# A change to a kernel

A Trainium2 kernel in raw Bass. Each change is traced through the code before it is run; then its result is given, and at the end why.

## The inputs

From the reference program:

~~~python
kernel_name = 'mk_rec_standalone_d1_rec_r8_160dc5'
~~~

The reference program's inputs, by name, type and shape:

~~~text
r_items: int32 [512, 50]
r_inputs: int32 [512, 50]
r_alias_inputs: int32 [512, 50]
L0_rec_item_features: float32 [12501, 128]
L0_rec_adj_row: int32 [150000]
L0_rec_adj_col: int32 [150000]
L0_rec_adj_val: float32 [150000]
L0_rec_emb: float32 [12501, 128]
L0_rec_w_1: float32 [256, 128]
L0_rec_w_2: float32 [128, 1]
L0_rec_glu1_w: float32 [128, 128]
L0_rec_glu1_b: float32 [128]
L0_rec_glu2_w: float32 [128, 128]
~~~

## The kernel

This version passes the check below. Parts that the changes do not touch are left out, as marked.

~~~python
from contextlib import ExitStack
import concourse.bass as bass
from concourse import mybir
ALU = mybir.AluOpType
ACT = mybir.ActivationFunctionType
AX_X = mybir.AxisListType.X
F32 = mybir.dt.float32
BF16 = mybir.dt.bfloat16
I32 = mybir.dt.int32
P = 128
W_K = 12.0
EPS = 1e-12
LAYERS = 2
def ge(eng, sem, value):
    if isinstance(value, int) and value <= 0:
        return
    eng.wait_ge(sem, value)
def recommender_program(nc, items, inputs, alias, features, adj_row, adj_col, adj_val, emb,
                        w_1, w_2, glu1_w, glu1_b, glu2_w, out):
    B, L = items.shape
    N, D = emb.shape
    E = adj_row.shape[0]
    BT = B // P
    BUCKET = 256
    NB = -(-N // BUCKET)
    ROWS = NB * BUCKET
# ... lines 27 to 40 stand in the diff
    REM = N - (NS - 1) * 512
    TW = -(-NT // 3)
    with ExitStack() as ctx:
        def sb(name, shape, dt=F32):
# ... lines 45 to 51 stand in the diff
        big = sb("big", [P, ROWS])
        ring = sb("ring", [P, 2 * L * D])
        at = [0]
        def carve(base, words, dt=F32):
            v = base[:, at[0]:at[0] + words]
            at[0] += words
            return v if dt == F32 else v.bitcast(dt)
        e_row = carve(big, ECOLS, I32)
# ... lines 60 to 80 stand in the diff
        xT = carve(big, 2 * LG * P).rearrange("p (s n) -> p s n", s=2)
        ysum = carve(big, 2 * LG * P).rearrange("p (s n) -> p s n", s=2)
        nh2 = carve(big, 2 * LG * P).rearrange("p (s n) -> p s n", s=2)
        dmask = carve(big, 2 * LG * P).rearrange("p (s l n) -> p s l n", s=2, l=LG)
        hsT = carve(big, P)
        bias2 = carve(big, P)
        beta = carve(big, L)
        sess = carve(big, 4 * D).rearrange("p (s d) -> p s d", s=4)
        selT = carve(big, P)
        junk = carve(big, D)
# ... lines 91 to 129 stand in the diff
        it_f = sb("it_f", [P, BT, L])
        it_n = sb("it_n", [P, BT, L])
        al_f = sb("al_f", [P, BT, L])
        mask = sb("mask", [P, BT, L])
# ... lines 134 to 137 left out
        sidi = sb("sidi", [P, L, BT], I32)
# ... lines 139 to 152 left out
        bank = [ctx.enter_context(nc.psum_tensor(f"bank{i}", [P, 512], F32)) for i in range(8)]
        def octv(b):
            return bank[b][:, 0:NB * C].rearrange("p (b t) -> p b t", t=C)
        s_edge = sem("s_edge")
        s_sess = sem("s_sess")
        s_wts = sem("s_wts")
        s_cst = sem("s_cst")
        s_gate = sem("s_gate")
# ... lines 161 to 178 stand in the diff
        s_S = sem("s_S")
        s_mm = sem("s_mm")
        s_acc = sem("s_acc")
        s_t1 = sem("s_t1")
# ... lines 183 to 228 left out
        assert NB % GRP == 0
        emb_full = N // P
        emb_rest = N - emb_full * P
        tab = [t.rearrange("(g p) d -> p g d", p=P) for t in (table1, combined)]
# ... lines 233 to 239 stand in the diff
            for n, (dst, src) in enumerate(((e_row, adj_row), (e_col, adj_col), (e_val, adj_val))):
                sp.dma_start(dst[:, 0:COLS], src[0:COLS * P].rearrange("(p t) -> p t", t=COLS)).then_inc(s_edge, 16)
# ... lines 242 to 253 stand in the diff
                a, b = 2 * GRP * r, 2 * GRP * (r + 1)
                sp.dma_start(tab[0][:, a:b, :], big_rows[:, a:b, :]).then_inc(s_t1w, 16)
            sp.wait_ge(s_t1w, 16 * (NB // GRP))
            sp.dma_start(big_rows[:, 0:emb_full, :],
                         emb[0:emb_full * P, :].rearrange("(g p) d -> p g d", p=P)).then_inc(s_eld, 16)
            sp.wait_ge(s_fz, 1)
            sp.dma_start(big_rows[0:emb_rest, emb_full, :], emb[emb_full * P:N, :]).then_inc(s_eld, 16)
            sp.wait_ge(s_fz, 2)
            sp.dma_start(feat_rows[0:emb_rest, emb_full, :], features[emb_full * P:N, :]).then_inc(s_fld, 16)
            sp.dma_start(feat_rows[:, 0:emb_full, :],
                         features[0:emb_full * P, :].rearrange("(g p) d -> p g d", p=P)).then_inc(s_fld, 16)
            for r in range(NB // GRP):
                sp.wait_ge(s_cmb, GRP * (r + 1))
                a, b = 2 * GRP * r, 2 * GRP * (r + 1)
                sp.dma_start(tab[1][:, a:b, :], big_rows[:, a:b, :]).then_inc(s_cw, 16)
            for bt in range(BT):
                for q in range(-(-NS // 2)):
                    m = (-(-NS // 2)) * bt + q
                    sp.wait_ge(s_sca, m + 1)
                    if 2 * q + 1 < NS:
                        sp.wait_ge(s_scv, (NS // 2) * bt + q + 1)
                    a, b = 1024 * q, min(1024 * q + 1024, N)
                    sp.dma_start(out[bt * P:(bt + 1) * P, a:b], ostage[:, m % 4, 0:b - a]).then_inc(s_out[m % 4], 16)
            total = (-(-NS // 2)) * BT
            for i in range(4):
                sp.wait_ge(s_out[i], 16 * ((total - i + 3) // 4))
        @block.gpsimd
        def _(pool):
            pool.memset(acc[:, :], 0.0).then_inc(s_cst, 1)
            pool.memset(gate[:, :], 0.0).then_inc(s_gate, 1)
# ... lines 284 to 293 stand in the diff
            pool.iota(iota_l[:, :], [[1, L]], base=0, channel_multiplier=0,
# ... lines 295 to 301 stand in the diff
                               pattern=[[1, P]], channel_multiplier=-1).then_inc(s_cst, 1)
            def opened(n, waits):
                pool.wait_ge(s_gate, n + 1)
# ... lines 305 to 323 stand in the diff
                    pool.indirect_dma_start(msg[:, s, :], None, source,
                                            bass.IndirectOffsetOnAxis(cring[:, s:s + 1], 0)).then_inc(s_g[s], 16)
            for layer, source in enumerate((emb, table1)):
                if layer:
                    pool.wait_ge(s_t1w, 16 * (NB // GRP))
                for c in range(2):
                    gather_step(layer, source, c, c)
                with pool.Fori(1, NST // 2) as i:
                    for h in range(2):
                        gather_step(layer, source, 2 * i + h, h)
            pool.wait_ge(s_cw, 16 * (NB // GRP))
            pool.wait_ge(s_sid, 1)
            for bt in range(BT):
# ... lines 337 to 339 left out
                for l in range(L):
                    pool.indirect_dma_start(seq[:, half, l, :], None, combined,
                                            bass.IndirectOffsetOnAxis(sidi[:, l, bt:bt + 1], 0)
                                            ).then_inc(s_sq[half * NG + l // LG], 16)
        @block.scalar
        def _(act):
            for dst, src in ((it_i, items), (al_i, alias), (in_i, inputs)):
                act.dma_start(dst[:, :, :], src.rearrange("(b p) l -> p b l", p=P)).then_inc(s_sess, 16)
            act.dma_start(w1a[:, :], w_1[0:D, :]).then_inc(s_wts, 16)
            act.dma_start(w1b[:, :], w_1[D:2 * D, :]).then_inc(s_wts, 16)
            act.dma_start(w2c[:, :], w_2).then_inc(s_wts, 16)
            act.dma_start(g1[:, :], glu1_w).then_inc(s_wts, 16)
# ... lines 352 to 367 stand in the diff
            for g in range(NB):
                act.wait_ge(s_g2r, g + 1)
                for q in range(2):
                    ge(act, s_ssq, 2 * g + q - 1)
                    act.activation(sqj[:, q, :], acc[:, (2 * g + q) * D:(2 * g + q + 1) * D], ACT.Square,
                                   scale=1.0 / (LAYERS + 1), accum_out=ssq[:, 2 * g + q:2 * g + q + 1]).then_inc(s_ssq, 1)
# ... lines 374 to 376 left out
            for g in range(NB):
                ge(act, s_gnT, g - 1)
                for q in range(2):
                    last = act.activation(gnr[:, g % 2, q, :], acc[:, (2 * g + q) * D:(2 * g + q + 1) * D], ACT.Copy,
                                          scale=ginv2[:, 2 * g + q:2 * g + q + 1])
                last.then_inc(s_gn, 1)
            for bt in range(BT):
                for k in range(NG):
# ... lines 385 to 387 left out
                    act.copy(xT[:, m % 2, 0:w * P], bank[m % 2][:, 0:w * P]).then_inc(s_xc, 1)
# ... lines 389 to 391 left out
                    for j in range(w):
                        l = LG * k + j
                        last = act.activation(nh1[:, l * P:(l + 1) * P], bank[2 + m % 2][:, j * P:(j + 1) * P],
                                              ACT.Tanh, bias=posb[:, L - 1 - l:L - l])
                    last.then_inc(s_th, 1)
                act.wait_ge(s_x, NG * (bt + 1))
                act.copy(hsT[:, :], bank[4][:, 0:P]).then_inc(s_hsc, 1)
# ... lines 399 to 406 left out
                for n in range(0, NS, 2):
# ... lines 408 to 411 left out
                        act.wait_ge(s_out[m % 4], 16 * (m // 4))
                    act.copy(ostage[:, m % 4, 0:w], bank[5][:, 0:w]).then_inc(s_sca, 1)
        @block.vector
        def _(dve):
# ... lines 416 to 422 stand in the diff
                ins.then_inc(s_v, 1)
                dve.wait_ge(s_v, chain[0])
            dve.wait_ge(s_edge, 96)
# ... lines 426 to 459 stand in the diff
            link(dve.tensor_scalar(it_n[:, :, :], it_f[:, :, :], 0.0, float(N), ALU.is_lt, ALU.mult))
            link(dve.tensor_tensor(it_f[:, :, :], it_f[:, :, :], it_n[:, :, :], ALU.add))
            link(dve.tensor_scalar(it_n[:, :, :], it_f[:, :, :], 0.0, float(N - 1), ALU.max, ALU.min))
            link(dve.tensor_scalar(mask[:, :, :], in_i[:, :, :], 0.0, None, ALU.not_equal))
            link(dve.tensor_reduce(mcnt[:, :], mask[:, :, :], AX_X, ALU.add))
# ... lines 465 to 551 stand in the diff
                        dve.tensor_copy(big[:, 2 * D * g:2 * D * (g + 1)], bank[6][:, 0:2 * D]).then_inc(s_t1v, 1)
                    dve.wait_ge(s_t1w, 16 * (NB // GRP))
                    dve.memset(big_rows[:, emb_full, :], 0.0).then_inc(s_fz, 1)
            dve.memset(feat_rows[:, emb_full, :], 0.0).then_inc(s_fz, 1)
            dve.wait_ge(s_eld, 32)
            for g in range(NB):
                cols = slice(2 * D * g, 2 * D * (g + 1))
                dve.wait_ge(s_t2, g + 1)
                dve.tensor_tensor(acc[:, cols], bank[5 + g % 2][:, 0:2 * D], big[:, cols], ALU.add).then_inc(s_g2r, 1)
# ... lines 561 to 563 left out
                dve.scalar_tensor_tensor(big[:, cols], acc[:, cols], 1.0 / (LAYERS + 1), ring[:, cols],
                                         ALU.mult, ALU.add).then_inc(s_cmb, 1)
# ... lines 566 to 570 left out
            dve.tensor_scalar(ginv2[:, :], ginv[:, :], 1.0 / (LAYERS + 1), None, ALU.mult).then_inc(s_gi, 1)
            for g in range(NB):
                dve.wait_ge(s_gnT, g + 1)
                dve.tensor_copy(acc[:, 2 * D * g:2 * D * (g + 1)], bank[5 + g % 2][:, 0:2 * D]).then_inc(s_gnc, 1)
            dve.wait_ge(s_cw, 16 * (NB // GRP))
            for bt in range(BT):
                half = bt % 2
                for k in range(NG):
# ... lines 579 to 581 left out
                    for j in range(w):
                        last = dve.tensor_scalar(dmask[:, m % 2, j, :], ident[:, :],
                                                 maskn[:, bt, LG * k + j:LG * k + j + 1], None, ALU.mult)
                    last.then_inc(s_dm, 1)
                dve.wait_ge(s_p2, bt + 1)
                dve.tensor_scalar(bias2[:, :], bank[7][:, 0:P], b1c[:, 0:1], None, ALU.add).then_inc(s_b2, 1)
                dve.wait_ge(s_b2, bt + 1)
                for k in range(NG):
# ... lines 590 to 593 left out
                    dve.tensor_tensor(ysum[:, m % 2, 0:w * P].rearrange("p (l n) -> p l n", n=P),
                                      bank[5 + m % 2][:, 0:w * P].rearrange("p (l n) -> p l n", n=P),
                                      bias2[:, :].unsqueeze(1).broadcast_to([P, w, P]), ALU.add).then_inc(s_ya, 1)
                dve.wait_ge(s_bt, NG * (bt + 1))
                dve.tensor_tensor(beta[:, :], bank[7][:, 256:256 + L], mask[:, bt, :], ALU.mult).then_inc(s_bm, 1)
                dve.wait_ge(s_bm, bt + 1)
                for l in range(L):
                    if l >= 2:
                        dve.wait_ge(s_v, chain[0] + l - 1)
                        dve.scalar_tensor_tensor(sess[:, l % 4, :], seq[:, half, l, :], beta[:, l:l + 1],
                                                 sess[:, (l - 2) % 4, :], ALU.mult, ALU.add).then_inc(s_v, 1)
                    else:
                        dve.tensor_scalar(sess[:, l, :], seq[:, half, l, :], beta[:, l:l + 1], None,
                                          ALU.mult).then_inc(s_v, 1)
                chain[0] += L
                dve.wait_ge(s_v, chain[0])
                dve.tensor_tensor(junk[:, :], sess[:, (L - 1) % 4, :], sess[:, (L - 2) % 4, :], ALU.add).then_inc(s_ss, 1)
# ... lines 611 to 618 left out
                dve.tensor_scalar(sess[:, 1, :], junk[:, :], rown[:, 3:4], W_K, ALU.mult, ALU.mult).then_inc(s_sn, 1)
                dve.wait_ge(s_sT, bt + 1)
                dve.tensor_copy(selT[:, :], bank[7][:, 384:384 + P]).then_inc(s_sTc, 1)
                for n in range(1, NS, 2):
                    m = (-(-NS // 2)) * bt + n // 2
                    dve.wait_ge(s_sc, NS * bt + n + 1)
                    if m >= 4:
                        dve.wait_ge(s_out[m % 4], 16 * (m // 4))
                    dve.tensor_copy(ostage[:, m % 4, 512:1024], bank[6][:, :]).then_inc(s_scv, 1)
# ... lines 628 to 664 stand in the diff
                    pe.wait_ge(s_g[h * T + u], 16 * ((NST // 2) * layer + it + 1))
                    pe.wait_ge(s_S, j + 1)
                    ge(pe, s_acc, j + 2 - PR)
                    pe.matmul(bank[u % PR][:, 0:BUCKET], msg[:, h * T + u, :], onehot[:, u % SR, :],
                              start=True, stop=True).then_inc(s_mm, 1)
            for layer in range(LAYERS):
                for c in range(2):
                    products(layer, c, 0, c)
                with pe.Fori(1, NST // 2) as i:
                    for h in range(2):
                        products(layer, 2 * i + h, i, h)
                pe.wait_ge(s_acc, NT * (layer + 1) + 1)
                for g in range(NB):
# ... lines 678 to 681 left out
                    for q in range(2):
                        last = pe.transpose(bank[5 + g % 2][:, q * D:(q + 1) * D],
                                            acc[:, (2 * g + q) * D:(2 * g + q + 1) * D], ident[:, :])
                    last.then_inc((s_t1, s_t2)[layer], 1)
            for g in range(NB):
# ... lines 687 to 690 left out
                for q in range(2):
                    last = pe.transpose(bank[5 + g % 2][:, q * D:(q + 1) * D], gnr[:, g % 2, q, :], ident[:, :])
                last.then_inc(s_gnT, 1)
            for bt in range(BT):
# ... lines 695 to 701 left out
                for k in range(NG):
# ... lines 703 to 712 left out
                    for j in range(w):
                        last = pe.transpose(bank[m % 2][:, j * P:(j + 1) * P], seq[:, half, LG * k + j, :], ident[:, :])
                    last.then_inc(s_x, 1)
# ... lines 716 to 722 left out
                def read_out(k):
# ... lines 724 to 729 left out
                    for j in range(w):
                        l = LG * k + j
                        last = pe.matmul(bank[7][:, 256 + l:257 + l], nh2[:, m % 2, j * P:(j + 1) * P], w2c[:, :],
                                         start=True, stop=True)
                    last.then_inc(s_bt, 1)
# ... lines 735 to 749 left out
                pe.transpose(bank[7][:, 384:384 + P], sess[:, 1, :], ident[:, :]).then_inc(s_sT, 1)
# ... lines 751 to 779 left out
~~~

## The check

Each version is built for the chip and then run in the instruction-level simulator with its race detector on. The run must end, and the outputs must be finite and agree with the reference within bounds. A version can fail by a data race, a semaphore race, a deadlock, NaN or inf, wrong values, a read of memory that it has not written, or a refusal by the build. The simulator fills memory that was never written with NaN and refuses most reads of bytes that still belong to an earlier tile. The race detector takes semaphore waits and drains, with what follows from them, as order. Queue order serves between TensorE's matmuls and transposes, except in the row-tile case below; on another engine it does not order a compute instruction's write after an earlier compute instruction's read, whatever the distance. It also counts as data races, when nothing orders them, two engines on one PSUM bank and 32-partition quadrant, reads included; two matmuls from different row tiles of one tiling mode into one bank and quadrant; and two Pool instructions in which different Q7 cores both read or both write the same 16 partitions, the cores being counted from each operand's start partition. A wait on an engine's compute instruction covers its earlier compute instructions. Most reads of SBUF or PSUM bytes last written under another tensor's name are refused, padding included.

## Change 1, to the kernel above

~~~diff
--- before.py
+++ after.py
@@ -27,14 +27,18 @@
     COLS = E // P
     TAIL = E - COLS * P
     C = 8
-    NCH = -(-(COLS + 1) // C)
-    LAST = COLS + 1 - (NCH - 1) * C
-    ECOLS = NCH * C
-    NT = (E + NB * (P - 1)) // P
-    T = 10
+    SG = 10
+    GR = -(-(COLS + 1) // (C * SG))
+    R = 4
+    NK = -(-(SG * C * P + NB * (R - 1)) // (R * P))
+    LC = NK * R
+    ECOLS = (GR * SG + 1) * C
+    T = 20
+    NT = -(-((E + GR * NB * (R - 1) + NB * (P - 1)) // P) // T) * T
     NST = NT // T
+    FAR = float(2 ** 20)
     SR, PR = 10, 5
-    assert NT % T == 0 and NST % 2 == 0 and NCH % 2 == 1 and D == P and 0 < TAIL < P
+    assert NST % 2 == 0 and SG % 2 == 0 and D == P and 0 < TAIL < P and T % SR == 0 and SR % PR == 0
     LG = 4
     NG = -(-L // LG)
     NS = -(-N // 512)
@@ -45,7 +49,7 @@
             return ctx.enter_context(nc.sbuf_tensor(name, shape, dt))
         def sem(name):
             return ctx.enter_context(nc.semaphore(name))
-        slots = nc.dram_tensor("sorted_edges", [P * NT, 4], F32).ap()
+        slots = nc.dram_tensor("sorted_edges", [NT * P // R, 2 * R], F32).ap()
         table1 = nc.dram_tensor("table1", [ROWS, D], F32).ap()
         combined = nc.dram_tensor("combined", [ROWS, D], F32).ap()
         acc = sb("acc", [P, ROWS])
@@ -60,21 +64,30 @@
         e_col = carve(big, ECOLS, I32)
         e_val = carve(big, ECOLS)
         bkt_i = carve(big, ECOLS, I32)
-        pay = carve(big, ECOLS * 4).rearrange("p (t w) -> p t w", w=4)
         bkt = carve(big, ECOLS // 2, BF16)
-        eqm = carve(big, ECOLS // 2, BF16)
-        eqj = carve(big, ECOLS // 2, BF16)
-        eqk = carve(big, ECOLS // 2, BF16)
+        col_f = carve(big, ECOLS)
+        code = carve(big, ECOLS)
+        block_at = carve(big, NK * P)
         assert at[0] <= ROWS
         at[0] = 0
         tile_iota = carve(ring, NT)
         tile_ge = carve(ring, NT // 2, BF16)
+        at_p = carve(ring, 2 * C * P).rearrange("p (h t n) -> p h t n", h=2, t=C)
+        at_c = carve(ring, 2 * C * 2 * LC).rearrange("p (h t w n) -> p h t w n", h=2, t=C, w=2)
+        begun = carve(ring, NK * P)
+        gofs = carve(ring, GR * NB).rearrange("p (g b) -> p g b", g=GR)
+        delta = carve(ring, GR * (NB + 1)).rearrange("p (g b) -> p g b", g=GR)
+        dstep = carve(ring, GR * (NB + 1)).rearrange("p (g b) -> p g b", g=GR)
+        rank = carve(ring, NB * C).rearrange("p (b t) -> p b t", t=C)
+        assert at[0] <= 2 * L * D
+        sorted_rows = big[:, 0:-(-NT // P) * 2 * P].rearrange("p (m s w) -> p m s w", w=2, s=P)
         at[0] = 0
-        meta = carve(ring, NT * 4, F32)
+        m_code = carve(ring, NT, I32)
+        m_lo = carve(ring, NT)
+        m_val = carve(ring, NT)
+        m_col = carve(ring, NT, I32)
         msg = carve(ring, 2 * T * D).rearrange("p (s d) -> p s d", d=D)
         onehot = carve(ring, SR * BUCKET).rearrange("p (s r) -> p s r", r=BUCKET)
-        mring = carve(ring, 2 * T * 4)
-        cring = carve(ring, 2 * T, I32)
         assert at[0] <= 2 * L * D
         at[0] = 0
         nh1 = carve(big, L * P)
@@ -91,39 +104,51 @@
         rown = carve(big, 8)
         assert at[0] <= ROWS
         seq = ring[:, :].rearrange("p (h l d) -> p h l d", h=2, l=L)
-        ostage = sb("ostage", [P, 4, 512 * 2])
+        stage = sb("stage", [P, 4 * 512 * 2])
+        ostage = stage[:, :].rearrange("p (s n) -> p s n", s=4)
         gnr = sb("gnr", [P, 2, 2, D])
         ident = sb("ident", [P, P])
         ones = sb("ones", [P, P])
         onesb = sb("onesb", [P, P], BF16)
         lower = sb("lower", [P, P], BF16)
-        zerob = sb("zerob", [P, P], BF16)
         iota_r = sb("iota_r", [P, BUCKET])
-        iota_b = sb("iota_b", [P, NB])
         iota_bc = sb("iota_bc", [P, NB, C], BF16)
         iota_l = sb("iota_l", [P, L])
-        gate = sb("gate", [P, 2])
-        counts = sb("counts", [P, NB])
+        gate = sb("gate", [P, 3])
         toti = sb("toti", [P, NB], I32)
         toti2 = sb("toti2", [P, NB], I32)
         sqj = sb("sqj", [P, 2, D])
-        rown0 = sb("rown0", [P, 1])
+        prime = sb("prime", [P, 1])
+        tot = sb("tot", [P, NB])
+        gcnt_now = sb("gcnt_now", [P, NB])
         ginv2 = sb("ginv2", [P, 2 * NB])
         ntile = sb("ntile", [P, NB])
         cum = sb("cum", [P, NB])
         start = sb("start", [P, NB])
         junkb = sb("junkb", [P, NB])
+        at[0] = 0
+        counts = [carve(stage, GR * NB, dt).rearrange("p (g b) -> p g b", b=NB) for dt in (F32, I32, I32, F32, F32)]
+        gcnt, gpad_i, gpad_j, gpad, gcum = counts
+        lstart = sb("lstart", [P, GR + 1, NB + 1])
+        lscol = sb("lscol", [NB + 1, GR])
+        dscol = sb("dscol", [NB + 1, GR])
+        dsnow = sb("dsnow", [NB + 1, 1])
+        block_id = sb("block_id", [P, NK])
+        block_to = sb("block_to", [P, NK], I32)
+        iota_p4 = sb("iota_p4", [P, P])
+        iota_c4 = sb("iota_c4", [P, NK, R])
+        moved = sb("moved", [P, LC, 2])
+        mlo = sb("mlo", [P, 2 * T])
+        mval = sb("mval", [P, 2 * T])
+        cring = sb("cring", [P, 2 * T], I32)
         startc = sb("startc", [P, 1])
         tile_off = sb("tile_off", [1, NT], I32)
         base = sb("base", [P, 2, NB])
         oh = sb("oh", [P, 2, NB, C], BF16)
-        rank = sb("rank", [P, NB, C])
         posf = sb("posf", [P, C])
         posi = sb("posi", [P, C], I32)
-        pos_p = sb("pos_p", [P, C], I32)
-        pos_j = sb("pos_j", [P, C], I32)
-        slot_i = sb("slot_i", [P, 2, C], I32)
-        pring = sb("pring", [P, 2, C * 4])
+        place_i = sb("place_i", [P, 2, C], I32)
+        place_f = sb("place_f", [P, 2, 2, C])
         it_i = sb("it_i", [P, BT, L], I32)
         al_i = sb("al_i", [P, BT, L], I32)
         in_i = sb("in_i", [P, BT, L], I32)
@@ -161,18 +186,30 @@
         s_init = sem("s_init")
         s_zero = sem("s_zero")
         s_v = sem("s_v")
-        s_bkt = sem("s_bkt")
-        s_eqm = sem("s_eqm")
-        s_eqs = sem("s_eqs")
-        s_cntv = sem("s_cntv")
-        s_tot = sem("s_tot")
+        s_oh1 = sem("s_oh1")
+        s_h = sem("s_h")
+        s_red = sem("s_red")
+        s_ls = sem("s_ls")
+        s_lc = sem("s_lc")
+        s_lcc = sem("s_lcc")
         s_tge = sem("s_tge")
         s_toff = sem("s_toff")
         s_oh = sem("s_oh")
+        s_base = sem("s_base")
         s_rank = sem("s_rank")
         s_rel = sem("s_rel")
-        s_slot = sem("s_slot")
-        s_sct = [sem(f"s_sct{h}") for h in range(2)]
+        s_tot = sem("s_tot")
+        s_place = sem("s_place")
+        s_pm = sem("s_pm")
+        s_bg = sem("s_bg")
+        s_dst = sem("s_dst")
+        s_to = sem("s_to")
+        s_gev = sem("s_gev")
+        s_sct = sem("s_sct")
+        s_free = sem("s_free")
+        s_mtr = sem("s_mtr")
+        s_mtc = sem("s_mtc")
+        s_mta = sem("s_mta")
         s_meta = sem("s_meta")
         s_mr = sem("s_mr")
         s_g = [sem(f"s_g{u}") for u in range(2 * T)]
@@ -233,7 +270,6 @@
         big_rows = big[:, :].rearrange("p (g d) -> p g d", d=D)
         acc_rows = acc[:, :].rearrange("p (g d) -> p g d", d=D)
         feat_rows = ring[:, 0:ROWS].rearrange("p (g d) -> p g d", d=D)
-        HALVES = (NCH + 1) // 2, NCH // 2
         @block.sync
         def _(sp):
             sp.wait_ge(s_init, 3)
@@ -242,12 +278,14 @@
                 sp.dma_start(dst[0:TAIL, COLS:COLS + 1],
                              src[COLS * P:E].rearrange("(p t) -> p t", t=1)).then_inc(s_edge, 16)
             sp.wait_ge(s_cst, 1)
-            sp.dma_start(slots.rearrange("(p j) w -> p (j w)", p=P), acc[:, 0:NT * 4]).then_inc(s_zero, 16)
-            for h in range(2):
-                full = HALVES[h] if h != (NCH - 1) % 2 else HALVES[h] - 1
-                sp.wait_ge(s_sct[h], 16 * (C * full + (LAST if h == (NCH - 1) % 2 else 0)))
-            sp.wait_ge(s_toff, 3)
-            sp.dma_start(meta, slots.rearrange("(p j) w -> p (j w)", p=P)).then_inc(s_meta, 16)
+            sp.dma_start(slots.rearrange("(p x) w -> p (x w)", p=P), acc[:, 0:NT * 2]).then_inc(s_zero, 16)
+            sp.wait_ge(s_free, GR + 1)
+            lines = slots.rearrange("(j x) w -> j (x w)", x=P // R)
+            full = NT // P
+            sp.dma_start(big[:, 0:full * 2 * P].rearrange("p (m w) -> p m w", m=full),
+                         lines[0:full * P, :].rearrange("(m p) w -> p m w", p=P)).then_inc(s_meta, 16)
+            sp.dma_start(big[0:NT - full * P, full * 2 * P:(full + 1) * 2 * P], lines[full * P:NT, :]
+                         ).then_inc(s_meta, 16)
             for r in range(NB // GRP):
                 sp.wait_ge(s_t1a, (GRP * (r + 1) + 1) // 2)
                 sp.wait_ge(s_t1v, (GRP * (r + 1)) // 2)
@@ -284,10 +322,7 @@
             pool.memset(ones[:, :], 1.0).then_inc(s_cst, 1)
             pool.memset(ident[:, :], 0.0).then_inc(s_cst, 1)
             pool.memset(onesb[:, :], 1.0).then_inc(s_cst, 1)
-            pool.memset(zerob[:, :], 0.0).then_inc(s_cst, 1)
             pool.iota(iota_r[:, :], [[1, BUCKET]], base=0, channel_multiplier=0,
-                      allow_small_or_imprecise_dtypes=True).then_inc(s_cst, 1)
-            pool.iota(iota_b[:, :], [[1, NB]], base=0, channel_multiplier=0,
                       allow_small_or_imprecise_dtypes=True).then_inc(s_cst, 1)
             pool.iota(iota_bc[:, :, :], [[1, NB], [0, C]], base=0, channel_multiplier=0,
                       allow_small_or_imprecise_dtypes=True).then_inc(s_cst, 1)
@@ -295,7 +330,15 @@
                       allow_small_or_imprecise_dtypes=True).then_inc(s_cst, 1)
             pool.iota(tile_iota[:, :], [[1, NT]], base=0, channel_multiplier=0,
                       allow_small_or_imprecise_dtypes=True).then_inc(s_cst, 1)
-            pool.wait_ge(s_cst, 10)
+            pool.iota(iota_p4[:, :], [[R, P]], base=0, channel_multiplier=0,
+                      allow_small_or_imprecise_dtypes=True).then_inc(s_cst, 1)
+            pool.iota(iota_c4[:, :, :], [[R * P, NK], [1, R]], base=0, channel_multiplier=0,
+                      allow_small_or_imprecise_dtypes=True).then_inc(s_cst, 1)
+            pool.iota(block_at[:, :], [[R, NK * P]], base=0, channel_multiplier=0,
+                      allow_small_or_imprecise_dtypes=True).then_inc(s_cst, 1)
+            pool.iota(block_id[:, :], [[P, NK]], base=0, channel_multiplier=1,
+                      allow_small_or_imprecise_dtypes=True).then_inc(s_cst, 1)
+            pool.wait_ge(s_cst, 12)
             pool.affine_select(out=ident[:, :], in_=ident[:, :], compare_op=ALU.not_equal, fill=1.0, base=0,
                                pattern=[[-1, P]], channel_multiplier=1).then_inc(s_cst, 1)
             pool.affine_select(out=lower[:, :], in_=onesb[:, :], compare_op=ALU.is_gt, fill=0.0, base=0,
@@ -305,19 +348,19 @@
                 for s, v in waits:
                     ge(pool, s, v)
                 pool.tensor_tensor(gate[:, 0:1], gate[:, 1:2], gate[:, 1:2], ALU.add).then_inc(s_gate, 1)
-            def scatter_step(c, h, n):
-                opened(c, [(s_slot, c + 1)])
-                for t in range(n):
-                    k = TAIL if n == LAST and t == LAST - 1 else P
-                    pool.indirect_dma_start(slots, bass.IndirectOffsetOnAxis(slot_i[0:k, h, t:t + 1], 0),
-                                            pring[0:k, h, 4 * t:4 * t + 4], None).then_inc(s_sct[h], 16)
+            pool.sem_inc(s_free, 1)
             pool.wait_ge(s_zero, 16)
-            with pool.Fori(0, NCH // 2) as i:
-                for h in range(2):
-                    scatter_step(2 * i + h, h, C)
-            scatter_step(NCH - 1, (NCH - 1) % 2, LAST)
+            with pool.Fori(0, GR) as g:
+                opened(g, [(s_gev, g + 2), (s_to, g + 1)])
+                for k in range(NK):
+                    pool.indirect_dma_start(slots, bass.IndirectOffsetOnAxis(block_to[:, k:k + 1], 0),
+                                            moved[:, k * R:(k + 1) * R, :].rearrange("p r w -> p (r w)"), None,
+                                            bounds_check=NT * P // R - 1, oob_is_err=False).then_inc(s_sct, 16)
+                pool.wait_ge(s_free, g + 1)
+                pool.wait_ge(s_sct, 16 * NK * (g + 1))
+                pool.tensor_tensor(gate[:, 2:3], gate[:, 1:2], gate[:, 1:2], ALU.add).then_inc(s_free, 1)
             def gather_step(layer, source, c, h):
-                opened(NCH + NST * layer + c, [(s_mr, NST * layer + c + 1)] +
+                opened(GR + NST * layer + c, [(s_mr, NST * layer + c + 1)] +
                        ([(s_mm, NT * layer + T * (c - 1))] if not (isinstance(c, int) and c < 2) else []))
                 for u in range(T):
                     s = h * T + u
@@ -352,16 +395,22 @@
             act.dma_start(g2[:, :], glu2_w).then_inc(s_wts, 16)
             act.dma_start(b1c[:, :], glu1_b.rearrange("(p o) -> p o", o=1)).then_inc(s_wts, 16)
             act.dma_start(erow[:, :], emb[0:L, :]).then_inc(s_wts, 16)
-            for n in range(NB // 2):
-                act.wait_ge(s_eqm, n + 1)
-                ge(act, s_eqs, n)
-                act.activation(eqk, eqm, ACT.Copy, accum_out=counts[:, 2 * n + 1:2 * n + 2]).then_inc(s_eqs, 1)
             act.wait_ge(s_wT, 3)
             act.copy(g1T[:, :], bank[5][:, 0:D]).then_inc(s_wTc, 1)
             act.copy(g2T[:, :], bank[5][:, D:2 * D]).then_inc(s_wTc, 1)
             act.copy(eT[:, :], bank[5][:, 2 * D:2 * D + L]).then_inc(s_wTc, 1)
             act.wait_ge(s_pos, 1)
             act.copy(posb[:, :], bank[6][:, 0:L]).then_inc(s_posc, 1)
+            act.sem_inc(s_gev, 1)
+            with act.Fori(0, GR) as g:
+                act.wait_ge(s_pm, 2 + SG * (g + 1))
+                act.wait_ge(s_free, g + 1)
+                act.copy(moved[:, :, :].rearrange("p c w -> p w c"),
+                         bank[4][:, 0:2 * LC].rearrange("p (w c) -> p w c", w=2)).then_inc(s_gev, 1)
+            for m in range(-(-NT // P)):
+                w = min(P, NT - P * m)
+                act.wait_ge(s_mtr, m + 1)
+                act.copy(m_val[:, m * P:m * P + w], bank[2 + m % 2][:, 0:w]).then_inc(s_mta, 1)
             for g in range(0, NB, 2):
                 act.wait_ge(s_t1, g + 1)
                 act.copy(big[:, 2 * D * g:2 * D * (g + 1)], bank[5][:, 0:2 * D]).then_inc(s_t1a, 1)
@@ -416,7 +465,7 @@
             dve.memset(e_row[:, COLS:ECOLS], -1).then_inc(s_init, 1)
             dve.memset(e_col[:, COLS:ECOLS], 0).then_inc(s_init, 1)
             dve.memset(e_val[:, COLS:ECOLS], 0.0).then_inc(s_init, 1)
-            dve.memset(pay[:, :, 3:4], 0.0).then_inc(s_init, 1)
+            dve.memset(lstart[:, GR, :], 0.0).then_inc(s_init, 1)
             chain = [0]
             def link(ins):
                 chain[0] += 1
@@ -426,34 +475,58 @@
             dve.wait_ge(s_init, 4)
             link(dve.tensor_single_scalar(bkt_i, e_row, BUCKET.bit_length() - 1, ALU.arith_shift_right))
             link(dve.tensor_copy(bkt, bkt_i))
-            for b in range(NB):
-                if b % 2:
-                    ge(dve, s_eqs, b // 2)
-                    dve.tensor_scalar(eqm, bkt, float(b), None, ALU.is_equal).then_inc(s_eqm, 1)
-                else:
-                    ge(dve, s_cntv, b // 2)
-                    dve.tensor_scalar(eqj, bkt, float(b), 0.0, ALU.is_equal, ALU.add,
-                                      accum_out=counts[:, b:b + 1]).then_inc(s_cntv, 1)
-            link(dve.tensor_single_scalar(bkt_i, e_row, BUCKET - 1, ALU.bitwise_and))
-            dve.tensor_copy(pay[:, :, 0:1], bkt_i.unsqueeze(2)).then_inc(s_bkt, 1)
-            dve.tensor_scalar(pay[:, :, 1:2], e_col.unsqueeze(2), 0.0, float(N - 1), ALU.max, ALU.min).then_inc(s_bkt, 1)
-            dve.tensor_copy(pay[:, :, 2:3], e_val.unsqueeze(2)).then_inc(s_bkt, 1)
-            dve.wait_ge(s_tot, 1)
-            link(dve.tensor_scalar(toti[:, :], bank[4][:, 0:NB], float(P - 1), None, ALU.add))
+            dve.sem_inc(s_red, 1)
+            dve.wait_ge(s_cst, 14)
+            with dve.Fori(0, GR) as g:
+                for s in range(SG):
+                    dve.wait_ge(s_h, SG * g + s + 1)
+                    dve.tensor_tensor(oh[:, s % 2, :, :], iota_bc[:, :, :],
+                                      bkt[:, bass.ds((SG * g + s) * C, C)].unsqueeze(1).broadcast_to([P, NB, C]),
+                                      ALU.is_equal).then_inc(s_oh1, 1)
+                dve.wait_ge(s_h, SG * (g + 1) + 2)
+                dve.wait_ge(s_red, g + 1)
+                dve.tensor_reduce(gcnt_now[:, :], octv(4), AX_X, ALU.add).then_inc(s_red, 1)
+                dve.wait_ge(s_red, g + 2)
+                dve.tensor_copy(gcnt[:, bass.ds(g, 1), :], gcnt_now[:, :].unsqueeze(1)).then_inc(s_v, 1)
+            chain[0] += GR
+            dve.wait_ge(s_v, chain[0])
+            link(dve.tensor_scalar(gpad_i[:, :, :], gcnt[:, :, :], float(R - 1), None, ALU.add))
+            link(dve.tensor_single_scalar(gpad_j[:, :, :], gpad_i[:, :, :], -R, ALU.bitwise_and))
+            link(dve.tensor_copy(gpad[:, :, :], gpad_j[:, :, :]))
+            for g in range(GR):
+                last = dve.tensor_tensor_scan(gcum[:, g, :], ones[:, 0:NB], gpad[:, g, :], 0.0, ALU.mult, ALU.add)
+            link(last)
+            dve.tensor_copy(lstart[:, 0:GR, NB:NB + 1], gcum[:, :, NB - 1:NB])
+            link(dve.tensor_tensor(lstart[:, 0:GR, 0:NB], gcum[:, :, :], gpad[:, :, :], ALU.subtract))
+            link(dve.tensor_reduce(tot[:, :], gpad[:, :, :].rearrange("p g b -> p b g"), AX_X, ALU.add))
+            link(dve.tensor_scalar(toti[:, :], tot[:, :], float(P - 1), None, ALU.add))
             link(dve.tensor_single_scalar(toti2[:, :], toti[:, :], P.bit_length() - 1, ALU.arith_shift_right))
             link(dve.tensor_copy(ntile[:, :], toti2[:, :]))
-            dve.wait_ge(s_cst, 12)
             link(dve.tensor_tensor_scan(cum[:, :], ones[:, 0:NB], ntile[:, :], 0.0, ALU.mult, ALU.add))
             link(dve.tensor_tensor(start[:, :], cum[:, :], ntile[:, :], ALU.subtract))
-            link(dve.tensor_scalar(base[:, 0, :], start[:, :], float(P), None, ALU.mult))
+            link(dve.tensor_scalar(gofs[:, 0, :], start[:, :], float(P), None, ALU.mult))
+            for g in range(1, GR):
+                link(dve.tensor_tensor(gofs[:, g, :], gofs[:, g - 1, :], gpad[:, g - 1, :], ALU.add))
+            dve.memset(delta[:, :, NB:NB + 1], FAR)
+            link(dve.tensor_tensor(delta[:, :, 0:NB], gofs[:, :, :], lstart[:, 0:GR, 0:NB], ALU.subtract))
+            link(dve.tensor_scalar(delta[:, :, :], delta[:, :, :], 1.0 / R, None, ALU.mult))
+            dve.tensor_copy(dstep[:, :, 0:1], delta[:, :, 0:1])
+            dve.tensor_tensor(dstep[:, :, 1:NB + 1], delta[:, :, 1:NB + 1], delta[:, :, 0:NB], ALU.subtract).then_inc(s_ls, 1)
             link(dve.tensor_tensor_reduce(junkb[0:NB, :], start[0:NB, :], ident[0:NB, 0:NB], 1.0, 0.0,
                                           ALU.mult, ALU.add, startc[0:NB, :]))
             dve.tensor_scalar(tile_ge[0:NB, :], tile_iota[0:NB, :], startc[0:NB, 0:1], None, ALU.is_ge).then_inc(s_tge, 1)
+            dve.wait_ge(s_lc, 1)
+            dve.tensor_copy(lscol[:, :], bank[5][0:NB + 1, 0:GR])
+            dve.tensor_copy(dscol[:, :], bank[5][0:NB + 1, GR:2 * GR]).then_inc(s_lcc, 1)
             dve.wait_ge(s_tge, 2)
             for n in range(3):
                 a, b = n * TW, min(NT, (n + 1) * TW)
                 dve.tensor_scalar(tile_off[0:1, a:b], bank[5 + n][0:1, 0:b - a], -1.0, float(BUCKET),
                                   ALU.add, ALU.mult).then_inc(s_toff, 1)
+            link(dve.tensor_single_scalar(bkt_i, e_row, BUCKET - 1, ALU.bitwise_and))
+            link(dve.tensor_scalar(col_f, e_col, 0.0, float(N - 1), ALU.max, ALU.min))
+            link(dve.scalar_tensor_tensor(code, col_f, float(BUCKET), bkt_i, ALU.mult, ALU.add))
+            link(dve.scalar_tensor_tensor(code, bkt, 0.0, code, ALU.is_ge, ALU.mult))
             dve.wait_ge(s_sess, 48)
             dve.tensor_copy(al_f[:, :, :], al_i[:, :, :])
             link(dve.tensor_copy(it_f[:, :, :], it_i[:, :, :]))
@@ -465,87 +538,116 @@
             link(dve.reciprocal(mrec[:, :], mcnt[:, :]))
             for bt in range(BT):
                 link(dve.tensor_scalar(maskn[:, bt, :], mask[:, bt, :], mrec[:, bt:bt + 1], None, ALU.mult))
-            def build(c, h):
+            def build(n, h):
                 dve.tensor_tensor(oh[:, h, :, :], iota_bc[:, :, :],
-                                  bkt[:, bass.ds(c * C, C)].unsqueeze(1).broadcast_to([P, NB, C]),
+                                  bkt[:, bass.ds(n * C, C)].unsqueeze(1).broadcast_to([P, NB, C]),
                                   ALU.is_equal).then_inc(s_oh, 1)
-            def place(c, it, h, v0):
-                dve.wait_ge(s_rank, c + 1)
-                dve.tensor_tensor(rank[:, :, :], octv(h), base[:, h, :].unsqueeze(2).broadcast_to([P, NB, C]),
-                                  ALU.add).then_inc(s_rel, 1)
-                dve.tensor_tensor(base[:, 1 - h, :], base[:, h, :], bank[2 + h][:, 0:NB], ALU.add).then_inc(s_rel, 1)
-                dve.wait_ge(s_rel, 2 * c + 2)
-                dve.tensor_tensor(rank[:, :, :], rank[:, :, :], oh[:, h, :, :], ALU.mult).then_inc(s_v, 1)
-                dve.wait_ge(s_v, v0 + 1)
+            def sort_step(g, s, v):
+                n, h = SG * g + s, s % 2
+                build(n + 1, 1 - h)
+                dve.wait_ge(s_rank, n + 1)
+                if s < SG - 1:
+                    dve.tensor_tensor(base[:, 1 - h, :], base[:, h, :], bank[2 + h][:, 0:NB], ALU.add).then_inc(s_base, 1)
+                else:
+                    dve.tensor_copy(base[:, 1 - h, :], lstart[:, bass.ds(g + 1, 1), 0:NB].rearrange("p o b -> p (o b)")
+                                    ).then_inc(s_base, 1)
+                dve.tensor_tensor(rank[:, :, :], octv(h), oh[:, h, :, :], ALU.mult).then_inc(s_rel, 1)
+                dve.wait_ge(s_rel, n + 3)
                 dve.tensor_reduce(posf[:, :], rank[:, :, :].rearrange("p b t -> p t b"), AX_X, ALU.add).then_inc(s_v, 1)
-                dve.wait_ge(s_v, v0 + 2)
+                dve.wait_ge(s_v, v + 1)
                 dve.tensor_copy(posi[:, :], posf[:, :]).then_inc(s_v, 1)
-                dve.wait_ge(s_v, v0 + 3)
-                dve.tensor_single_scalar(pos_p[:, :], posi[:, :], P - 1, ALU.bitwise_and)
-                dve.tensor_single_scalar(pos_j[:, :], posi[:, :], P.bit_length() - 1,
-                                         ALU.arith_shift_right).then_inc(s_v, 1)
-                dve.wait_ge(s_v, v0 + 4)
-                ge(dve, s_sct[h], 16 * C * it)
-                dve.scalar_tensor_tensor(slot_i[:, h, :], pos_p[:, :], float(NT), pos_j[:, :], ALU.mult, ALU.add)
-                dve.tensor_copy(pring[:, h, :].rearrange("p (t w) -> p t w", w=4),
-                                pay[:, bass.ds(c * C, C), :]).then_inc(s_slot, 1)
+                dve.wait_ge(s_v, v + 2)
+                dve.tensor_single_scalar(place_i[:, 0, :], posi[:, :], (P - 1) * R, ALU.bitwise_and)
+                dve.tensor_single_scalar(place_i[:, 1, :], posi[:, :], ~((P - 1) * R), ALU.bitwise_and).then_inc(s_v, 1)
+                dve.wait_ge(s_v, v + 3)
+                dve.tensor_copy(place_f[:, h, :, :], place_i[:, :, :]).then_inc(s_v, 1)
+                dve.wait_ge(s_v, v + 4)
+                dve.wait_ge(s_pm, n + 1)
+                for t in range(C):
+                    e = n * C + t
+                    dve.tensor_scalar(at_p[:, h, t, :], iota_p4[:, :], place_f[:, h, 0, t:t + 1], None, ALU.is_equal)
+                    dve.tensor_scalar(at_c[:, h, t, 0, :], iota_c4[:, :, :].rearrange("p k r -> p (k r)"),
+                                      place_f[:, h, 1, t:t + 1], code[:, bass.ds(e, 1)], ALU.is_equal, ALU.mult)
+                    dve.tensor_scalar(at_c[:, h, t, 1, :], iota_c4[:, :, :].rearrange("p k r -> p (k r)"),
+                                      place_f[:, h, 1, t:t + 1], e_val[:, bass.ds(e, 1)], ALU.is_equal, ALU.mult
+                                      ).then_inc(s_place, 1)
+            def targets(g, part):
+                if part == 0:
+                    dve.tensor_copy(dsnow[:, :], dscol[:, bass.ds(g, 1)])
+                    dve.tensor_scalar(begun[0:NB + 1, :], block_at[0:NB + 1, :], lscol[:, bass.ds(g, 1)], None,
+                                      ALU.is_ge).then_inc(s_bg, 1)
+                else:
+                    dve.wait_ge(s_dst, g + 1)
+                    dve.wait_ge(s_free, g + 1)
+                    dve.tensor_tensor(block_to[:, :], bank[7][:, 0:NK], block_id[:, :], ALU.add).then_inc(s_to, 1)
             def session_rows(l):
                 for bt in range(BT):
                     dve.scalar_tensor_tensor(junkl[:, bt, :], iota_l[:, :], al_f[:, bt, bass.ds(l, 1)], it_n[:, bt, :],
                                              ALU.is_equal, ALU.mult, accum_out=sidf[:, bass.ds(l, 1), bt])
-            def sort_pair(it, v):
-                for h in range(2):
-                    build(2 * it + h + 1, 1 - h)
-                    place(2 * it + h, it, h, v + 4 * h)
-            dve.wait_ge(s_bkt, 3)
+            v0 = chain[0]
+            dve.wait_ge(s_lcc, 1)
+            dve.sem_inc(s_rel, 2)
+            dve.tensor_copy(base[:, 0, :], lstart[:, 0, 0:NB]).then_inc(s_base, 1)
             build(0, 0)
-            v0 = chain[0]
-            sort_pair(0, v0)
-            with dve.Fori(1, L + 1) as i:
-                sort_pair(i, v0 + 8 * i)
-                session_rows(i - 1)
-            with dve.Fori(L + 1, NCH // 2) as i:
-                sort_pair(i, v0 + 8 * i)
-            place(NCH - 1, NCH // 2, 0, v0 + 4 * (NCH - 1))
-            chain[0] = v0 + 4 * NCH
+            with dve.Fori(0, GR) as g:
+                for s in range(SG):
+                    sort_step(g, s, v0 + 4 * (SG * g + s))
+                    if s == 1:
+                        targets(g, 0)
+                    if s == 5:
+                        targets(g, 1)
+            chain[0] = v0 + 4 * SG * GR
+            with dve.Fori(0, L) as i:
+                dve.wait_ge(s_v, v0 + 4 * SG * GR + i)
+                session_rows(i)
+                dve.tensor_copy(prime[:, :], iota_l[:, 0:1]).then_inc(s_v, 1)
+            chain[0] += L
+            dve.wait_ge(s_v, chain[0])
             dve.tensor_copy(sidi[:, :, :], sidf[:, :, :]).then_inc(s_sid, 1)
+            for m in range(-(-NT // P)):
+                w = min(P, NT - P * m)
+                dve.wait_ge(s_mtr, m + 1)
+                dve.tensor_copy(m_code[:, m * P:m * P + w], bank[m % 2][:, 0:w]).then_inc(s_mtc, 1)
+            dve.wait_ge(s_mtc, -(-NT // P))
+            dve.tensor_single_scalar(m_col, m_code, BUCKET.bit_length() - 1, ALU.arith_shift_right)
+            link(dve.tensor_single_scalar(m_code, m_code, BUCKET - 1, ALU.bitwise_and))
+            link(dve.tensor_copy(m_lo, m_code))
+            dve.wait_ge(s_mta, -(-NT // P))
             def fetch(c, h, layer):
-                dve.tensor_copy(mring[:, h * T * 4:(h + 1) * T * 4], meta[:, bass.ds(c * T * 4, T * 4)])
-                dve.tensor_copy(cring[:, h * T:(h + 1) * T].unsqueeze(2),
-                                meta[:, bass.ds(c * T * 4, T * 4)].rearrange("p (t w) -> p t w", w=4)[:, :, 1:2]
-                                ).then_inc(s_mr, 1)
-            def round_step(layer, c, h, first=False, last=False):
+                dve.tensor_copy(mlo[:, h * T:(h + 1) * T], m_lo[:, bass.ds(c * T, T)])
+                dve.tensor_copy(mval[:, h * T:(h + 1) * T], m_val[:, bass.ds(c * T, T)])
+                dve.tensor_copy(cring[:, h * T:(h + 1) * T], m_col[:, bass.ds(c * T, T)]).then_inc(s_mr, 1)
+            def one_hot(u):
+                dve.tensor_scalar(onehot[:, u % SR, :], iota_r[:, :], mlo[:, u:u + 1], mval[:, u:u + 1],
+                                  ALU.is_equal, ALU.mult).then_inc(s_S, 1)
+            def round_step(layer, c, h, last=False):
+                if not last:
+                    fetch(c + 1, 1 - h, layer)
                 for u in range(T):
-                    if not first:
-                        dve.wait_ge(s_mm, NT * layer + T * (c - 1) + u + 1)
-                    if not last:
-                        if u == 0:
-                            dve.wait_ge(s_mr, NST * layer + c + 1)
-                        o = (h * T + u) * 4
-                        dve.tensor_scalar(onehot[:, u % SR, :], iota_r[:, :], mring[:, o:o + 1], mring[:, o + 2:o + 3],
-                                          ALU.is_equal, ALU.mult).then_inc(s_S, 1)
-                    if not first:
-                        off = dve.value_load(tile_off[0:1, bass.ds(T * (c - 1) + u, 1)], min_val=0,
-                                             max_val=ROWS - BUCKET)
-                        ge(dve, s_acc, NT * layer + T * (c - 1) + u + 1)
-                        dve.tensor_tensor(acc[:, bass.ds(off, BUCKET)], acc[:, bass.ds(off, BUCKET)],
-                                          bank[u % PR][:, 0:BUCKET], ALU.add).then_inc(s_acc, 1)
-            dve.memset(rown0[:, :], 0.0).then_inc(s_acc, 1)
-            dve.wait_ge(s_meta, 16)
-            dve.wait_ge(s_toff, 3)
+                    j = NT * layer + T * c + u
+                    dve.wait_ge(s_mm, j + 1)
+                    if not last or u + SR < T:
+                        if u + SR == T:
+                            dve.wait_ge(s_mr, NST * layer + c + 2)
+                        one_hot((h * T + u + SR) % (2 * T))
+                    off = dve.value_load(tile_off[0:1, bass.ds(T * c + u, 1)], min_val=0, max_val=ROWS - BUCKET)
+                    dve.wait_ge(s_acc, j + 1)
+                    dve.tensor_tensor(acc[:, bass.ds(off, BUCKET)], acc[:, bass.ds(off, BUCKET)],
+                                      bank[u % PR][:, 0:BUCKET], ALU.add).then_inc(s_acc, 1)
+            dve.sem_inc(s_acc, 1)
             dve.wait_ge(s_zero, 16)
             for layer in range(LAYERS):
                 if layer:
                     dve.wait_ge(s_mm, NT)
                 fetch(0, 0, layer)
-                round_step(layer, 0, 0, first=True)
-                fetch(1, 1, layer)
+                dve.wait_ge(s_mr, NST * layer + 1)
+                for u in range(SR):
+                    one_hot(u)
                 with dve.Fori(0, NST // 2 - 1) as i:
                     for h in range(2):
-                        round_step(layer, 2 * i + h + 1, 1 - h)
-                        fetch(2 * i + h + 2, h, layer)
-                round_step(layer, NST - 1, 1)
-                round_step(layer, NST, 0, last=True)
+                        round_step(layer, 2 * i + h, h)
+                round_step(layer, NST - 2, 0)
+                round_step(layer, NST - 1, 1, last=True)
                 if layer == 0:
                     for g in range(1, NB, 2):
                         dve.wait_ge(s_t1, g + 1)
@@ -628,37 +730,78 @@
         @block.tensor
         def _(pe):
             pe.wait_ge(s_wts, 112)
-            pe.wait_ge(s_cst, 12)
+            pe.wait_ge(s_cst, 14)
             pe.transpose(bank[5][:, 0:D], g1[:, :], ident[:, :]).then_inc(s_wT, 1)
             pe.transpose(bank[5][:, D:2 * D], g2[:, :], ident[:, :]).then_inc(s_wT, 1)
             pe.transpose(bank[5][:, 2 * D:2 * D + L], erow[:, :], ident[0:L, 0:L]).then_inc(s_wT, 1)
-            pe.wait_ge(s_cntv, (NB + 1) // 2)
-            pe.wait_ge(s_eqs, NB // 2)
-            pe.matmul(bank[4][:, 0:NB], ones[:, :], counts[:, :], start=True, stop=True).then_inc(s_tot, 1)
             pe.wait_ge(s_wTc, 3)
             pe.matmul(bank[6][:, 0:L], w1a[:, :], eT[:, :], start=True, stop=True).then_inc(s_pos, 1)
             pe.wait_ge(s_posc, 1)
+            pe.sem_inc(s_h, 2)
+            with pe.Fori(0, GR) as g:
+                pe.wait_ge(s_red, g + 1)
+                for s in range(SG):
+                    pe.wait_ge(s_oh1, SG * g + s + 1)
+                    pe.matmul(octv(4), onesb[:, :], oh[:, s % 2, :, :], start=(s == 0), stop=(s == SG - 1)).then_inc(s_h, 1)
+            pe.wait_ge(s_ls, 1)
+            for g in range(GR):
+                pe.matmul(bank[5][0:NB + 1, g:g + 1], lstart[0:1, g, :], ones[0:1, 0:1], start=True, stop=True)
+                last = pe.matmul(bank[5][0:NB + 1, GR + g:GR + g + 1], dstep[0:1, g, :], ones[0:1, 0:1],
+                                 start=True, stop=True)
+            last.then_inc(s_lc, 1)
+            pe.wait_ge(s_lcc, 1)
             pe.wait_ge(s_tge, 1)
             for n in range(3):
                 a, b = n * TW, min(NT, (n + 1) * TW)
                 last = pe.matmul(bank[5 + n][0:1, 0:b - a], onesb[0:NB, 0:1], tile_ge[0:NB, a:b], start=True, stop=True)
             last.then_inc(s_tge, 1)
-            def rank_step(c, h):
-                pe.wait_ge(s_oh, c + 1)
-                ge(pe, s_rel, 2 * (c - 1))
-                pe.matmul(octv(h), lower[:, :], oh[:, h, :, :], start=True, stop=False, skip_group_check=True)
+            pe.wait_ge(s_toff, 3)
+            def rank_step(n, h):
+                pe.wait_ge(s_oh, n + 1)
+                pe.wait_ge(s_base, n + 1)
+                pe.wait_ge(s_rel, n + 1)
+                pe.matmul(octv(h), ones[0:1, 0:P], base[0:1, h, :].unsqueeze(2).broadcast_to([1, NB, C]),
+                          start=True, stop=False, skip_group_check=True)
+                pe.matmul(octv(h), lower[:, :], oh[:, h, :, :], start=False, stop=False, skip_group_check=True)
                 for k in range(1, C):
                     pe.matmul(octv(h)[:, :, k:C], onesb[:, :], oh[:, h, :, 0:C - k], start=False, stop=(k == C - 1),
                               skip_group_check=True)
                 for t in range(C):
                     last = pe.matmul(bank[2 + h][:, 0:NB], onesb[:, :], oh[:, h, :, t], start=(t == 0), stop=(t == C - 1))
                 last.then_inc(s_rank, 1)
-            for c in range(2):
-                rank_step(c, c)
-            with pe.Fori(1, NCH // 2) as i:
-                for h in range(2):
-                    rank_step(2 * i + h, h)
-            rank_step(NCH - 1, 0)
+            pe.sem_inc(s_pm, 2)
+            rank_step(0, 0)
+            with pe.Fori(0, GR) as g:
+                for s in range(SG):
+                    n, h = SG * g + s, s % 2
+                    if s < SG - 1:
+                        rank_step(n + 1, 1 - h)
+                    if s == 0:
+                        pe.wait_ge(s_gev, g + 1)
+                    for t in range(C):
+                        pe.wait_ge(s_place, n * C + t + 1)
+                        last = pe.matmul(bank[4][:, 0:2 * LC], at_p[:, h, t, :],
+                                         at_c[:, h, t, :, :].rearrange("p w c -> p (w c)"),
+                                         start=(s == 0 and t == 0), stop=(s == SG - 1 and t == C - 1),
+                                         skip_group_check=True)
+                    last.then_inc(s_pm, 1)
+                    if s == SG - 1:
+                        rank_step(n + 1, 1 - h)
+                    if s == 3:
+                        pe.wait_ge(s_bg, g + 1)
+                        for k in range(NK):
+                            last = pe.matmul(bank[7][:, k:k + 1], begun[0:NB + 1, k * P:(k + 1) * P], dsnow[:, :],
+                                             start=True, stop=True)
+                        last.then_inc(s_dst, 1)
+            pe.wait_ge(s_meta, 32)
+            pe.wait_ge(s_rel, 2 + SG * GR)
+            for m in range(-(-NT // P)):
+                w = min(P, NT - P * m)
+                ge(pe, s_mtc, m - 1)
+                ge(pe, s_mta, m - 1)
+                for q in range(2):
+                    last = pe.transpose(bank[2 * q + m % 2][:, 0:w], sorted_rows[0:w, m, :, q], ident[0:w, 0:w])
+                last.then_inc(s_mtr, 1)
             def products(layer, c, it, h):
                 for u in range(T):
                     j = NT * layer + T * c + u
~~~

### Trace

1. Diff hunks in order.
   - Constants: `SG`, `GR`, `R`, `NK`, `LC`, `T=20`, padded `NT`, `FAR`.
   - `slots` becomes [NT*P/R, 2R].
   - Carves: `big` gains `col_f`, `code`, `block_at`. `ring` gains `at_p`, `at_c`, `begun`, `gofs`, `delta`, `dstep`, `rank`, then `m_code`, `m_lo`, `m_val`, `m_col`.
   - `stage` carries the counts. New small tensors: `lstart`, `lscol`, `place_f`, `moved`, `mlo`, `mval`, `cring`.
   - Semaphores: `s_oh1`, `s_h`, `s_red`, `s_ls`, `s_lc`, `s_base`, `s_place`, `s_pm`, `s_bg`, `s_dst`, `s_to`, `s_gev`, `s_free`, `s_mtr`, `s_mtc`, `s_mta` and others.
   - Sync: zeroing and read-back of `slots`. Pool: new iotas, block scatter per group. Scalar: `moved` and `m_val` evacuation.
   - Vector: histogram, offsets, `sort_step`, `targets`, metadata split, pipelined `round_step`. Tensor: histogram into bank 4, ranks into banks 0-3, placement into bank 4, targets into bank 7, metadata transposes.

2. Histogram. `pe.sem_inc(s_h, 2)` precedes the loop. The build for s waits `s_h >= SG*g+s+1`. For s=2, g=0 that is 3, so matmul 0 has finished with `oh[0]`. The reduce waits 12 for g=0, all ten matmuls, and PE's next group waits `s_red >= 2`, so bank 4 is not shared.
   Can the reduce of g=1 overwrite `gcnt_now` while the copy of g=0 still reads it? The copy has no wait of its own, but the builds of g=1 follow it, PE waits on `s_oh1` and Vector waits on `s_h`. A wait covers earlier instructions of that engine, which orders the copy.

3. Offsets. The link chain runs scan, subtract, reduce, `ntile`, `cum`, `start`, `gofs`. The unlinked memset of `delta[:, :, NB]` is followed by a linked write to other columns, whose wait covers it before the scaling reads both. `lstart[:, GR, :]` comes from the initial memset. Deltas are multiples of R, so the division stays integral.

4. Ranks. `rank_step(n)` waits `s_base >= n+1` and `s_rel >= n+1`. With two preloaded increments, n=2 needs 3, the multiply of step 0, which came after the bank 2 read of step 0. Banks 0 and 2 are free. `build(n+1)` for n=1 rewrites `oh[0]`, read by PE rank 0 (waited through `s_rank`) and by the multiply of step 0 (waited through `s_rel >= 3`). The last build reads columns up to (GR*SG+1)*C, exactly ECOLS.

5. Placement. `posf`, `posi`, `place_i` and `place_f` each have their reader waited through `s_v` at v+1 to v+4. `at_p[:, h]` at step n waits `s_pm >= n+1`; preloaded with 2, step 2 needs 3, so PE step 0 is done. `iota_p4` holds 4p, compared with `pos & 508`; `iota_c4` holds 512k+r, compared with the remaining bits. The two masks split the position without overlap.

6. Cycle check. PE's `rank_step(n+1)` needs `build(n+1)` and the base write, both issued in Vector step n before its `s_pm` wait. At s=3 PE needs `s_bg` from s=1; at s=5 Vector needs `s_dst`. Group g waits `s_free >= g+1`, given by Pool after group g-1, which needs only `s_gev` and `s_to` of g-1. No cycle forms.

7. Scatter. `block_to` for g waits `s_free >= g+1`, after Pool waited for all 16*NK counts of the previous group, so the shared count is read only at its full total. `moved` has the same guard. FAR/R = 2^18 is meant to push trailing blocks past the bound, where `oob_is_err=False` drops them.

8. Read-back. Sync waits `s_free >= GR+1`, which follows the last placement, so `e_val`, `code` and `bkt` in `big` are dead. PE waits `s_meta >= 32`, then transposes into banks 0/1 for codes and 2/3 for values. Tile m>=2 waits both evacuations of m-2. Scalar's `m_val` writes overlay old `ring` data, whose PE readers precede `s_mtr`.

9. The metadata split on Vector reads:
   `dve.wait_ge(s_mtc, -(-NT // P))`
   `dve.tensor_single_scalar(m_col, m_code, BUCKET.bit_length() - 1, ALU.arith_shift_right)`
   `link(dve.tensor_single_scalar(m_code, m_code, BUCKET - 1, ALU.bitwise_and))`
   The first wait orders the evacuation copies before the shift. Does anything order the shift's read of `m_code` before the masked write into the same NT words? The shift carries no increment. `link` issues its instruction, increments `s_v` and only then waits, so its wait stands after the masked write. No wait or drain lies between the two, and no other engine forms a round trip there. The previous link is long finished and covers only earlier instructions. The check states that Vector queue order does not order a write after an earlier read, whatever the distance. The Trainium skill's Vector page describes a pipeline flush between operations, but says it is not a data-visibility fence and does not make a same-engine dependence safe. The whole of `m_code` is read by one instruction and overwritten by the next, unordered on every schedule.

10. The later link does cover `m_col` before `fetch` reads it, so only this write-after-read is open. In `round_step`, `fetch(c+1, 1-h)` rewrites `mlo` half 1-h after the last tile of c-1, whose matmul waited on its `s_S` and was waited through `s_mm`, so that reuse is ordered.

11. Weighing. The counts, ring reuses and bank handovers traced above close. The unlinked shift followed by the in-place mask of `m_code` does not, and it is independent of timing. The forecast is a data race reported between those two Vector instructions, with the values perhaps still right.

Verdict before the run: it fails with a data race (chance of passing: 9 in 100).

### Result

The version passed the check.

## Why change 1 passed

A near version failed with a data race:

~~~text
PsumBankConflict: PSUM bank conflict (core 0): DVE READ(bank0) and the earlier Activation READ(bank0) both use PSUM bank 0, partitions 0-31, and nothing orders them: the earlier instruction is Activation instruction #30 and engine DVE is only synchronized with Activation instructions through #29.
Prior Instruction I-1566 : ACT TensorCopy wait:S[s_mtr]>=1 out=[dt.float32@ring_set+2480:[[12800, 128], [1, 128]]] in=[dt.float32@bank0_set+128:[[512, 128], [1, 128]]]  update:S[s_mta]++1
Current Instruction I-4686 : DVE TensorCopy wait:S[s_mtr]>=1 out=[dt.int32@ring_set:[[12800, 128], [1, 128]]] in=[dt.float32@bank0_set:[[512, 128], [1, 128]]]  update:S[s_mtc]++1
~~~

From that version to this one:

~~~diff
--- before.py
+++ after.py
@@ -411,5 +411,5 @@
                 w = min(P, NT - P * m)
                 act.wait_ge(s_mtr, m + 1)
-                act.copy(m_val[:, m * P:m * P + w], bank[m % 2][:, P:P + w]).then_inc(s_mta, 1)
+                act.copy(m_val[:, m * P:m * P + w], bank[2 + m % 2][:, 0:w]).then_inc(s_mta, 1)
             for g in range(0, NB, 2):
                 act.wait_ge(s_t1, g + 1)
@@ -801,5 +801,5 @@
                 ge(pe, s_mta, m - 1)
                 for q in range(2):
-                    last = pe.transpose(bank[m % 2][:, q * P:q * P + w], sorted_rows[0:w, m, :, q], ident[0:w, 0:w])
+                    last = pe.transpose(bank[2 * q + m % 2][:, 0:w], sorted_rows[0:w, m, :, q], ident[0:w, 0:w])
                 last.then_inc(s_mtr, 1)
             def products(layer, c, it, h):
~~~

A place where a near version broke is the metadata read-back, where Vector takes codes and Scalar takes values from PSUM after one `s_mtr` count. The near version put both transposes of a block into `bank[m % 2]`. At `s_mtr` 1 both engines read bank 0, at different columns, and the run stopped with "DVE READ(bank0) and the earlier Activation READ(bank0)". The rule comes from the message and the PSUM page of the Trainium skill: two engines on one bank and 32-partition quadrant collide, reads included, whichever columns they use.

This version writes `bank[2 * q + m % 2]`: codes in banks 0/1, values in 2/3, and Scalar reads `bank[2 + m % 2][:, 0:w]`.

Reuse is guarded on both sides. Block 2 returns to banks 0 and 2 after `ge(pe, s_mtc, m - 1)` and `ge(pe, s_mta, m - 1)`, each a wait for 1, so both block 0 copies are finished. Before the first transpose, `pe.wait_ge(s_rel, 2 + SG * GR)` covers Vector's last reads of the rank banks 0 to 3, since the last multiply is the last of them. `s_meta >= 32` covers both read-back DMAs.

The trace in hindsight. Step 9 went wrong, and the open hazard of step 10 and the forecast of step 11 rest on it. It treated the unlinked shift from `m_code` into `m_col`, followed by `link(dve.tensor_single_scalar(m_code, m_code, BUCKET - 1, ALU.bitwise_and))`, as a reported race. The absence of a wait between the two is read correctly, and the stated rule on a write after an earlier read would flag it, yet the run did not. The run does not say why; likely the detector accepts this pair, where one engine reads and then rewrites the same tile with the same pattern. The skill's stale-data warning, which step 9 leaned on, measures a read after a write, the opposite direction. Its pages also call VectorE's queue strict FIFO. The check's rule sets that queue order aside, so it does not explain the pass, and the printed code alone does not settle the detector's choice. For the chip this pass settles nothing.

Step 8 named the right banks and waits but left out `s_rel`, which protects their first reuse, and never asked whether Vector and Scalar could meet in one bank.

To carry over. When a change lets two engines evacuate PSUM on the same semaphore count, check that their tiles lie in different banks or quadrants, not merely different columns, and that the writer waits for both before reuse.
